# A change to a kernel

A Trainium2 kernel in Tile for eight cores. Each change is traced through the code before it is run; then its result is given, and at the end why.

## The inputs

From the reference program:

~~~python
kernel_name = 'mk_macaron_d1_jaxref_r4_87b581'
_drawn_inputs = setup_float32
def setup_float32(seed: int=0):
    np.random.seed(seed)
    _w = jnp.asarray
    def _L0_attn_setup():
        import jax, jax.numpy as jnp
        import numpy as np
        EPS = 1e-15
        HEAD_DIM = 32
        PAD_VAL = 1.0
        key = jax.random.key(0)
        k1, k2, k3, k4 = jax.random.split(key, 4)
        B, N, C = (2, 1024, 512)
        s = 1.0 / np.sqrt(C).astype(np.float32)
        x = jax.random.normal(k1, (B, N, C), jnp.float32)
        w_qkv = jax.random.normal(k2, (3 * C, C), jnp.float32) * s
        w_proj = jax.random.normal(k3, (C, C), jnp.float32) * s
        b_proj = jax.random.normal(k4, (C,), jnp.float32) * 0.01
        return {'x': x, 'w_qkv': w_qkv, 'w_proj': w_proj, 'b_proj': b_proj}
    _L0_attn_in = _L0_attn_setup()
    def _L0_ffn_setup():
        import jax, jax.numpy as jnp
        import numpy as np
        GROUP_SIZE = 64
        def ternary_quant(w_fp32, g=GROUP_SIZE):
            w = w_fp32.astype(jnp.bfloat16)
            w_g = w.reshape(-1, g)
            scale = jnp.clip(jnp.mean(jnp.abs(w_g), axis=-1, keepdims=True), 1e-08, None)
            q = jnp.clip(jnp.round(w_g / scale), -1, 1)
            w_hat = (q * scale).reshape(w.shape)
            return w + jax.lax.stop_gradient(w_hat - w)
        def rms_norm(x):
            eps = jnp.finfo(x.dtype).eps.astype(jnp.float32)
            xf = x.astype(jnp.float32)
            inv = jax.lax.rsqrt(jnp.mean(xf * xf, axis=-1, keepdims=True) + eps)
            return (xf * inv).astype(x.dtype)
        key = jax.random.key(0)
        k1, k2, k3 = jax.random.split(key, 3)
        B, S, D = (2, 512, 512)
        H = 4 * D
        x = jax.random.normal(k1, (B, S, D), dtype=jnp.float32).astype(jnp.bfloat16)
        w_gate_up = jax.random.normal(k2, (2 * H, D), dtype=jnp.float32) * 0.02
        w_proj = jax.random.normal(k3, (D, H), dtype=jnp.float32) * 0.02
        return {'x': x, 'w_gate_up': w_gate_up, 'w_proj': w_proj}
    _L0_ffn_in = _L0_ffn_setup()
    _d = {'L0_attn_x': _L0_attn_in['x'], 'L0_attn_w_qkv': _L0_attn_in['w_qkv'], 'L0_attn_w_proj': _L0_attn_in['w_proj'], 'L0_attn_b_proj': _L0_attn_in['b_proj'], 'L0_ffn_w_gate_up': _L0_ffn_in['w_gate_up'], 'L0_ffn_w_proj': _L0_ffn_in['w_proj']}
    _x0 = _d['L0_attn_x']
    _d['L0_attn_x'] = jax.random.normal(jax.random.fold_in(jax.random.key(0), 1), (4, 512, 512), dtype=_x0.dtype)
    del _x0
    return _d
def setup_float32(seed=0):
    import zlib
    import numpy as np
    out = dict(_drawn_inputs(seed))
    spreads = {}
    factors = {'L0_attn_b_proj': 6.522}
    for name, (base, spread) in spreads.items():
        noise = np.random.default_rng([zlib.crc32(name.encode()), seed]).standard_normal(out[name].shape)
        drawn = base * np.exp(spread * noise) if base else spread * noise
        out[name] = jnp.asarray(drawn.astype(out[name].dtype))
    for name, factor in factors.items():
        out[name] = (out[name] * factor).astype(out[name].dtype)
    return out
def setup_inputs():
    return {k: jnp.asarray(v).astype(jnp.bfloat16) for k, v in setup_float32(0).items()}
~~~

## The kernel

This version passes the check below.

~~~python
from concourse import bass, mybir
from concourse.libnrt import (
    PhysicalAddress,
    get_dma_mask_from_physical,
    logical_to_physical_core_id,
)
BF = mybir.dt.bfloat16
F32 = mybir.dt.float32
ACT = mybir.ActivationFunctionType
ALU = mybir.AluOpType
ENG = mybir.EngineType
TAIL = [(0, 256), (256, 128), (384, 128)]
PIECES = [(0, 1), (1, 2), (2, 4)]
LN_EPS = 1e-5
RMS_EPS = 1.1920928955078125e-07
DEN_EPS = 1e-15
def input_shard_spec():
    return {
        "L0_attn_x": ("core_a", ("core_b", "hbm"), None),
        "L0_ffn_w_gate_up": (("core_a", "core_b", "hbm"), None),
        "L0_ffn_w_proj": (None, ("core_a", "core_b", "hbm")),
        "L0_attn_w_proj": (("core_b", "hbm"), None),
    }
def _node_core(arm, rank):
    lg = arm.logical - arm.logical % 8 + rank
    return logical_to_physical_core_id(lg, arm.node_id_4, trn_type="TRN2")
def kernel(tc, ins, outs):
    nc = tc.nc
    x = ins["L0_attn_x"][:, :, :].flatten_outer_dims()
    wgu = ins["L0_ffn_w_gate_up"]
    wpf = ins["L0_ffn_w_proj"]
    wqkv = ins["L0_attn_w_qkv"]
    wpa = ins["L0_attn_w_proj"]
    bpa = ins["L0_attn_b_proj"]
    out = outs[0][:, :, :].flatten_outer_dims()
    PE, VE, SE, PO, SP = nc.tensor, nc.vector, nc.scalar, nc.gpsimd, nc.sync
    sb = tc.tile_pool(name="sb", bufs=1)
    wk = tc.tile_pool(name="wk", bufs=2)
    ps = tc.psum_pool(name="ps", bufs=1)
    with sb as sb, wk as wk, ps as ps, tc.manual_schedule():
        wraw = [sb.tile([128, 512], BF, name=f"wraw{i}") for i in range(2)]
        wraw23 = sb.tile([128, 2, 512], BF, name="wraw23")
        wraw += [wraw23[:, 0], wraw23[:, 1]]
        x0 = [sb.tile([128, 512], BF, name=f"x0_{t}") for t in range(2)]
        wpraw = sb.tile([128, 4, 256], BF, name="wpraw")
        awraw = [sb.tile([128, 512], BF, name=f"awraw{j}") for j in range(2)]
        bias_b = sb.tile([128, 512], BF, name="bias_b")
        SP.dma_start(out=x0[0][:], in_=x[0:128, :])
        SP.dma_start(out=wraw[0][:], in_=wgu[0:128, :])
        SP.dma_start(out=x0[1][:], in_=x[128:256, :])
        SP.dma_start(out=wraw[1][:], in_=wgu[128:256, :])
        SP.dma_start(out=wraw23[:], in_=wgu[256:512, :].rearrange("(t p) f -> p t f", p=128))
        SP.dma_start(out=wpraw[:], in_=wpf.rearrange("(t p) h -> p t h", p=128))
        gu_g = [None] + [sb.tile([128, 8, 4, 128], BF, name=f"gug{c}") for c in range(2, 4)]
        g1_g = [sb.tile([128, 8, 2, 128], BF, name=f"g1g{h}") for h in range(2)]
        gu_m = [sb.tile([128, 4, 128], BF, name=f"gum{c}") for c in range(1, 4)]
        g0_g = [sb.tile([128, 8, b - a, 128], BF, name=f"g0g{h}") for h, (a, b) in enumerate(PIECES)]
        g0_m = [sb.tile([128, b - a, 128], BF, name=f"g0m{h}") for h, (a, b) in enumerate(PIECES)]
        wp_g = [sb.tile([128, 8, 512], BF, name=f"wpg{u}") for u in range(2)]
        wp_m = [sb.tile([128, 512], BF, name=f"wpm{u}") for u in range(2)]
        aw_g = [sb.tile([128, 8, 4, 128], BF, name=f"awg{j}") for j in range(2)]
        aw_m = [sb.tile([128, 4, 128], BF, name=f"awm{j}") for j in range(2)]
        kv_a = [sb.tile([128, 4, 4, 33], BF, name=f"kva{t}") for t in range(2)]
        o_g = [sb.tile([128, 8, 512], BF, name="og0")] + [sb.tile([128, 8, 256], BF, name=f"og1{h}") for h in range(2)]
        warm = sb.tile([128, 512], BF, name="warm")
        ones1 = sb.tile([128, 1], BF, name="ones1")
        mhalf = sb.tile([128, 2], F32, name="mhalf")
        dum = sb.tile([128, 1], F32, name="dum")
        vaug = [[sb.tile([128, 8, 33], BF, name=f"vaug{t}{h}") for h in range(2)] for t in range(2)]
        ident_t = sb.tile([128, 128], BF, name="ident")
        blk64_t = sb.tile([128, 128], BF, name="blk64")
        maskh_t = sb.tile([128, 128], BF, name="maskh")
        ident, blk64, maskh = ident_t[:], blk64_t[:], maskh_t[:]
        mask4 = maskh.rearrange("p (h e) -> p h e", e=32)[:, :, 0]
        eps16 = sb.tile([128, 16], F32, name="eps16")
        VE.memset(dum[:], 0.0)
        VE.memset(warm[:], 0.0)
        PO.memset(ident, 1.0)
        PO.affine_select(out=ident, in_=ident, pattern=[[-1, 128]], compare_op=ALU.is_equal, fill=0.0, base=0, channel_multiplier=1)
        VE.memset(blk64, 0.0)
        for h in range(2):
            VE.memset(blk64_t[64 * h : 64 * h + 64, 64 * h : 64 * h + 64], 1.0 / 128.0)
        VE.memset(mhalf[:], -0.5)
        VE.memset(ones1[:], 1.0)
        VE.memset(eps16[:], DEN_EPS)
        VE.memset(maskh, 0.0)
        for h in range(4):
            VE.memset(maskh_t[32 * h : 32 * h + 32, 32 * h : 32 * h + 32], 1.0)
        for t in range(2):
            for h in range(2):
                VE.memset(vaug[t][h][:, :, 32:33], 1.0)
        SE.activation(dum[:], dum[:], ACT.Silu)
        def mm_bank():
            return ps.tile([128, 512], F32, name="mm", tag="mm", bufs=4)
        def tp_bank():
            return ps.tile([128, 4, 128], BF, name="tp", tag="tp", bufs=2)
        def warm_up(n):
            wb = ps.tile([128, 512], F32, name="big", tag="big", bufs=1)
            for _ in range(n):
                PE.matmul(wb[:], lhsT=warm[:, 0:128], rhs=warm[:], start=True, stop=True)
        shared = [t[:] for t in gu_g[1:] + g0_g + g1_g + wp_g + aw_g + kv_a + o_g]
        with tc.collective(replica_groups=[list(range(8))], shared_outs=shared, sems=18) as cc:
            sems = list(cc.sems)
            def gather(dst, src, k):
                inc = cc.remote_dma_broadcast_einops(dst, src, remote_sem=sems[k], repeat="R p f -> S p R f")
                cc.wait_inc(sems[k], inc, acquire=[dst])
            def q_abs(tp, n):
                ab = wk.tile([128, 512], BF, name="q_ab", tag="q_ab", bufs=4)
                SE.activation(ab[:, :n], tp, ACT.Abs, scale=2.0)
                return ab
            def q_sgn(tp, n):
                sg = wk.tile([128, 512], BF, name="q_sg", tag="q_sg", bufs=4)
                SE.activation(sg[:, :n], tp, ACT.Sign)
                return sg
            def q_mean(ab, n):
                S = ps.tile([128, 512], F32, name="big", tag="big", bufs=1)
                PE.matmul(S[:, :n], lhsT=blk64, rhs=ab[:, :n], start=True, stop=True)
                return S
            def q_ops(dst, S, ab, sg, n):
                sc = wk.tile([128, 512], BF, name="q_sc", tag="q_sc", bufs=2)
                u = wk.tile([128, 512], BF, name="q_u", tag="q_u", bufs=2)
                v = wk.tile([128, 512], BF, name="q_v", tag="q_v", bufs=2)
                return [
                    lambda: VE.tensor_scalar(sc[:, :n], S[:, :n], 1e-8, None, ALU.max),
                    lambda: VE.tensor_tensor(u[:, :n], ab[:, :n], sc[:, :n], ALU.is_gt),
                    lambda: VE.tensor_tensor(v[:, :n], sg[:, :n], sc[:, :n], ALU.mult),
                    lambda: VE.tensor_tensor(dst, u[:, :n], v[:, :n], ALU.mult),
                ]
            def q_fin(*a):
                for f in q_ops(*a):
                    f()
            def flat(ap):
                return ap.rearrange("p k n -> p (k n)")
            def gu_T(c, tp=None):
                tp = tp or tp_bank()
                for k in range(4):
                    PE.transpose(tp[:, k], wraw[c][:, 128 * k : 128 * (k + 1)], ident)
                return flat(tp[:])
            def wp_T(u):
                tp = tp_bank()
                for t in range(4):
                    PE.transpose(tp[:, t], wpraw[:, t, 128 * u : 128 * (u + 1)], ident)
                return flat(tp[:])
            def ln_stats(srcs):
                st = wk.tile([128, 2, 6], F32, name="ln_st", tag="ln_st", bufs=4)
                for i, s in enumerate(srcs):
                    VE.bn_stats(st[:, i, :], s)
                return st
            def ln_aggr(st, n):
                mv = wk.tile([128, 2], F32, name="ln_mv", tag="ln_mv", bufs=4)
                VE.bn_aggr(mv[:], st[:, 0:n, :])
                return mv
            def ln_rstd(mv):
                rs = wk.tile([128, 1], F32, name="ln_rs", tag="ln_rs", bufs=4)
                ve = wk.tile([128, 1], F32, name="ln_ve", tag="ln_ve", bufs=4)
                VE.tensor_scalar(ve[:], mv[:, 1:2], LN_EPS, None, ALU.add)
                PO.tensor_tensor(rs[:], ve[:], mhalf[:, 0:1], ALU.pow)
                return rs, ve
            def transpose4(src):
                tp = tp_bank()
                for k in range(4):
                    PE.transpose(tp[:, k], src[:, 128 * k : 128 * (k + 1)], ident)
                return tp
            def gu_w(j, R, k):
                if j == 0:
                    h = min(k, 2)
                    return g0_g[h][:, R, k - h, :], g0_g[h][:, R + 4, k - h, :]
                if j == 1:
                    return g1_g[k // 2][:, R, k % 2, :], g1_g[k // 2][:, R + 4, k % 2, :]
                return gu_g[j - 1][:, R, k, :], gu_g[j - 1][:, R + 4, k, :]
            def wp_w(i):
                j, R = i // 4, i % 4
                return wp_g[j % 2][:, 2 * R + j // 2, :]
            def unit_mm(bank, i, xnT, ks, tok=slice(0, 256), half_w=256, off=0, halves=(0, 1)):
                for h in halves:
                    for k in ks:
                        PE.matmul(
                            bank[:, 256 * h + off : 256 * h + off + half_w],
                            lhsT=gu_w(i // 4, i % 4, k)[h],
                            rhs=xnT[:, k, tok],
                            start=(k == 0 and (h == 0 or len(ks) == 4)),
                            stop=(k == 3),
                            skip_group_check=True,
                        )
            def unit_post(bank, hT_dst, sq_eng=PO, pair=False):
                def view(ap):
                    return ap.rearrange("p (a n) -> p a n", a=2) if pair else ap
                sl = wk.tile([128, 256], BF, name="f_sl", tag="f_sl", bufs=3)
                SE.activation(sl[:], bank[:, 0:256], ACT.Silu)
                VE.tensor_tensor(hT_dst, view(bank[:, 256:512]), view(sl[:]), ALU.mult)
                sq = wk.tile([128, 256], BF, name="f_sq", tag="f_sq", bufs=8)
                sq_eng.tensor_tensor(view(sq[:]), hT_dst, hT_dst, ALU.mult)
                return sq
            def rms_inv(ssp, n):
                iv = wk.tile([128, 2], F32, name="f_iv", tag="f_iv", bufs=4)
                inv = wk.tile([128, 2], F32, name="f_inv", tag="f_inv", bufs=4)
                VE.tensor_scalar(iv[:, :n], ssp, 4.0 / 2048.0, 4.0 * RMS_EPS, ALU.mult, ALU.add)
                PO.tensor_tensor(inv[:, :n], iv[:, :n], mhalf[:, :n], ALU.pow)
                return inv
            def late_loads():
                pid = SP.partition_id()
                for a in range(2):
                    SP.dma_start(out=awraw[0][64 * a : 64 * a + 64, :], in_=wqkv[bass.ds(pid * 64 + 512 * (a + 1), 64), :])
                return pid
            def late_loads2():
                with tc.If(pid < 4) as first:
                    SP.dma_start(out=awraw[1][:], in_=wqkv[bass.ds(pid * 128, 128), :])
                with first.Else():
                    SP.dma_start(out=awraw[1][:], in_=wpa[:, :])
            warm_up(5)
            tps = [tp_bank(), tp_bank()]
            for k in range(4):
                PE.transpose(tps[min(k, 1)][:, k], wraw[0][:, 128 * k : 128 * (k + 1)], ident)
            dmb = mm_bank()
            PE.matmul(dmb[:, 0:256], lhsT=warm[:, 0:128], rhs=warm[:, 0:256], start=True, stop=True)
            pcs = []
            for h, (a, b) in enumerate(PIECES):
                tp, n = flat(tps[min(h, 1)][:, a:b]), 128 * (b - a)
                pcs.append((q_abs(tp, n), q_sgn(tp, n), mm_bank()))
            def piece_mean(h):
                n = 128 * (PIECES[h][1] - PIECES[h][0])
                PE.matmul(pcs[h][2][:, :n], lhsT=blk64, rhs=pcs[h][0][:, :n], start=True, stop=True)
            piece_mean(0)
            tp1 = gu_T(1)
            piece_mean(1)
            piece_mean(2)
            tp2 = gu_T(2)
            tp3 = gu_T(3, ps.tile([128, 4, 128], BF, name="tp3", tag="ss", bufs=1))
            ab1 = q_abs(tp1, 512)
            S1 = q_mean(ab1, 512)
            def piece(h):
                ab, sg, S = pcs[h]
                n = 128 * (PIECES[h][1] - PIECES[h][0])
                return q_ops(flat(g0_m[h][:]), S, ab, sg, n)
            def piece_gather(h):
                gather(g0_g[h][:].rearrange("p R k n -> p R (k n)"), flat(g0_m[h][:]), h)
            ve2 = wk.tile([128, 2, 2], F32, name="ve2", tag="ve2", bufs=1)
            def ve_op(t):
                VE.tensor_scalar(ve2[:, 0, t : t + 1], mv[t][:, 1:2], LN_EPS, None, ALU.add)
                PO.tensor_tensor(ve2[:, 1, t : t + 1], ve2[:, 0, t : t + 1], mhalf[:, 0:1], ALU.pow)
            st, mv = [None, None], [None, None]
            st[0] = ln_stats([x0[0][:]])
            mv[0] = ln_aggr(st[0], 1)
            st[1] = ln_stats([x0[1][:]])
            ve_op(0)
            p = piece(0)
            p[0]()
            mv[1] = ln_aggr(st[1], 1)
            p[1]()
            p[2]()
            ve_op(1)
            p[3]()
            piece_gather(0)
            xn = [wk.tile([128, 512], BF, name="ln_xn", tag="ln_xn", bufs=2) for t in range(2)]
            p = piece(1)
            nb = wk.tile([128, 2], F32, name="ln_nb", tag="ln_nb", bufs=1)
            def normalise(t):
                VE.scalar_tensor_tensor(nb[:, t : t + 1], mv[t][:, 0:1], -1.0, ve2[:, 1, t : t + 1], ALU.mult, ALU.mult)
                SE.activation(xn[t][:], x0[t][:], ACT.Identity, bias=nb[:, t : t + 1], scale=ve2[:, 1, t : t + 1])
            normalise(0)
            p[0]()
            p[1]()
            p[2]()
            normalise(1)
            p[3]()
            piece_gather(1)
            a1 = ab1, q_sgn(tp1, 512)
            p = piece(2)
            c1 = []
            for h in range(2):
                hs = slice(256 * h, 256 * h + 256)
                c1.append(q_ops(flat(gu_m[0][:, 2 * h : 2 * h + 2]), S1[:, hs], a1[0][:, hs], a1[1][:, hs], 256))
            for f in p:
                f()
            piece_gather(2)
            xnT1 = sb.tile([128, 4, 256], BF, name="xnT1")
            def c1_gather(h):
                gather(g1_g[h][:].rearrange("p R k n -> p R (k n)"), flat(gu_m[0][:, 2 * h : 2 * h + 2]), 3 if h == 0 else 15)
            tpx = [ps.tile([128, 4, 128], BF, name="tpx", tag="mm", bufs=4) for _ in range(2)]
            for t in range(2):
                for k in range(4):
                    PE.transpose(tpx[k // 2][:, 2 * (k % 2) + t], xn[t][:, 128 * k : 128 * (k + 1)], ident)
            tpw0 = wp_T(0)
            for k in range(2):
                SE.activation(xnT1[:, k, :], flat(tpx[0][:, 2 * k : 2 * k + 2]), ACT.Copy)
            SE.activation(xnT1[:, 2:4, :].rearrange("p k n -> p (k n)"), flat(tpx[1][:]), ACT.Copy)
            for h in range(2):
                for f in c1[h]:
                    f()
                if h == 0:
                    c1_gather(0)
            VE.memset(awraw[0][:, 0:1], 0.0)
            pid = late_loads()
            c1_gather(1)
            def prep_gu(c):
                tp = gu_T(c)
                return q_act(tp)
            def q_act(tp):
                return q_abs(tp, 512), q_sgn(tp, 512)
            def fin_gu(c, ab, sg, S=None):
                S = S or q_mean(ab, 512)
                q_fin(flat(gu_m[c - 1][:]), S, ab, sg, 512)
                gather(gu_g[c - 1][:].rearrange("p R k n -> p R (k n)"), flat(gu_m[c - 1][:]), c + 2)
            def prep_wp(u):
                tp = wp_T(u)
                return q_abs(tp, 512), q_sgn(tp, 512)
            def fin_wp(u, ab, sg):
                S = q_mean(ab, 512)
                q_fin(wp_m[u][:], S, ab, sg, 512)
                if u == 0:
                    gather(wp_g[0][:], wp_m[0][:], 6)
                else:
                    for h in range(2):
                        hs = slice(256 * h, 256 * h + 256)
                        gather(wp_g[1][:, :, hs], wp_m[1][:, hs], 7 if h == 0 else 16)
            def prep_aw():
                for j in range(2):
                    tp = tp_bank()
                    for k in range(4):
                        PE.transpose(tp[:, k], awraw[j][:, 128 * k : 128 * (k + 1)], ident)
                    SE.activation(aw_m[j][:], tp[:], ACT.Copy)
            def fin_aw():
                for j in range(2):
                    gather(aw_g[j][:].rearrange("p R k n -> p R (k n)"), flat(aw_m[j][:]), 8 if j == 0 else 17)
                VE.memset(bias_b[:, 0:1], 0.0)
                SP.dma_start(out=bias_b[:], in_=bpa[:].unsqueeze(0).to_broadcast([128, 512]))
            hT1 = sb.tile([128, 16, 256], BF, name="hT1")
            ssp = ps.tile([128, 2], F32, name="ss", tag="ss", bufs=1)
            pend = []
            toks = [slice(128 * t, 128 * (t + 1)) for t in range(2)]
            begun = []
            def ss1(kind, sq):
                for a in range(2):
                    t = a if kind is None else kind
                    PE.matmul(ssp[:, t : t + 1], lhsT=sq[:, 128 * a : 128 * (a + 1)], rhs=ones1[:], start=not begun, stop=True, skip_group_check=True)
                    begun.append(1)
            def post1(bank, i):
                pend.append((None, unit_post(bank, hT1[:, i, :])))
                if len(pend) > 4:
                    ss1(*pend.pop(0))
            def pair1(t, i, eng=PO, split=lambda: None, at=2):
                b = mm_bank()
                for a in range(2):
                    for h in range(2):
                        unit_mm(b, i + a, xnT1, range(4), tok=toks[t], half_w=128, off=128 * a, halves=(h,))
                        if 2 * a + h + 1 == at:
                            split()
                pend.append((t, unit_post(b, hT1[:, i : i + 2, toks[t]], eng, True)))
            banks = [mm_bank() for _ in range(4)]
            for i in range(4):
                unit_mm(banks[i], i, xnT1, (0,))
            a2 = q_act(tp2)
            for i in range(4):
                unit_mm(banks[i], i, xnT1, (1,))
            a3 = q_act(tp3)
            S2 = q_mean(a2[0], 512)
            tpw1 = wp_T(1)
            fin_gu(2, *a2, S2)
            VE.memset(awraw[1][:, 0:1], 0.0)
            late_loads2()
            for i in range(4):
                unit_mm(banks[i], i, xnT1, (2, 3))
                post1(banks[i], i)
                if i == 2:
                    S3 = q_mean(a3[0], 512)
            w0 = q_act(tpw0)
            fin_gu(3, *a3, S3)
            w1 = []
            nxt = {5: lambda: (fin_wp(0, *w0), w1.extend(q_act(tpw1)))}
            banks = [mm_bank() for _ in range(4)]
            for i in range(4):
                unit_mm(banks[i], 4 + i, xnT1, (0, 1))
            for i in range(4, 8):
                unit_mm(banks[i - 4], i, xnT1, (2, 3))
                post1(banks[i - 4], i)
                if i in nxt:
                    nxt[i]()
            pair1(0, 8, PO, lambda: fin_wp(1, *w1))
            ss1(*pend.pop(0))
            pair1(0, 10, PO, prep_aw)
            ss1(*pend.pop(0))
            ss1(*pend.pop(0))
            pair1(0, 12)
            fin_aw()
            ss1(*pend.pop(0))
            pair1(0, 14, VE)
            ss1(*pend.pop(0))
            x1 = [sb.tile([128, 512], BF, name=f"x1_{t}") for t in range(2)]
            x1b = [sb.tile([128, 512], BF, name=f"x1b_{t}") for t in range(2)]
            st0 = wk.tile([128, 3, 6], F32, name="ln_st0", tag="ln_st0", bufs=1)
            for h, hs in enumerate((slice(0, 256), slice(256, 384), slice(384, 512))):
                n = hs.stop - hs.start
                op0 = mm_bank()
                for i, u in enumerate([0, 1, 2, 3, 8, 9, 10, 11, 4, 5, 6, 7, 12, 13, 14, 15]):
                    PE.matmul(op0[:, 0:n], lhsT=hT1[:, u, toks[0]], rhs=wp_w(u)[:, hs], start=(i == 0), stop=(i == 15))
                    if h == 0:
                        if i in (1, 4, 7):
                            ss1(*pend.pop(0))
                if h == 0:
                    inv = rms_inv(ssp[:, 0:1], 1)
                VE.scalar_tensor_tensor(x1[0][:, hs], op0[:, 0:n], inv[:, 0:1], x0[0][:, hs], ALU.mult, ALU.add)
                VE.bn_stats(st0[:, h, :], x1[0][:, hs])
            xc = [wk.tile([128, 512], BF, name="ln_xn", tag="ln_xn", bufs=2) for t in range(2)]
            rst = [None, None]
            ept = [None, None]
            xcT = [sb.tile([128, 4, 128], BF, name=f"xcT{t}") for t in range(2)]
            def attn_ln_eps(t, rs, ve):
                rst[t] = rs
                ep = wk.tile([128, 1], F32, name="a_ep", tag="a_ep", bufs=2)
                ept[t] = wk.tile([128, 16], BF, name="a_ept", tag="a_ept", bufs=2)
                PO.tensor_tensor(ep[:], ve[:], rs[:], ALU.mult)
                PO.tensor_scalar(ept[t][:], eps16[:], ep[:], None, ALU.mult)
            def add_bias(t):
                PO.tensor_tensor(x1b[t][:], x1[t][:], bias_b[:], ALU.add)
            def halves_T(src, dst, both, e0=None):
                tps = [tp_bank(), tp_bank()]
                for h in range(2):
                    for k in range(2):
                        PE.transpose(tps[h][:, k], src[:, 128 * (2 * h + k) : 128 * (2 * h + k + 1)], ident)
                if e0 is None:
                    SE.activation(dst[:, 0:2, :], tps[0][:, 0:2], ACT.Copy)
                else:
                    e0.tensor_copy(dst[:, 0:2, :], tps[0][:, 0:2])
                if both:
                    VE.tensor_copy(dst[:, 2:4, :], tps[1][:, 0:2])
                else:
                    SE.activation(dst[:, 2:4, :], tps[1][:, 0:2], ACT.Copy)
            Ksb = sb.tile([128, 2, 512], BF, name="Ksb")
            qT = sb.tile([128, 2, 4, 128], BF, name="qT")
            kvb = [sb.tile([128, 4, 132], BF, name=f"kvb{t}") for t in range(2)]
            on = [sb.tile([128, 512], BF, name=f"on{t}") for t in range(2)]
            outT = [sb.tile([128, 4, 128], BF, name=f"outT{t}") for t in range(2)]
            x2 = [sb.tile([128, 512], BF, name=f"x2_{t}") for t in range(2)]
            xnT2 = [sb.tile([128, 4, 128], BF, name=f"xnT2_{t}") for t in range(2)]
            kps = {}
            vps = {}
            def attn_k(t, ks=(0, 4)):
                if ks[0] == 0:
                    kps[t] = mm_bank()
                kp = kps[t]
                for k in range(*ks):
                    PE.matmul(kp[:], lhsT=xcT[t][:, k, :], rhs=aw_g[0][:, :, k, 0:64], start=(k == 0), stop=(k == 3))
                if ks[1] == 4:
                    SE.activation(Ksb[:, t, :], kp[:], ACT.Relu, scale=rst[t][:])
            def attn_v(t, h, ks=(0, 4)):
                if ks[0] == 0:
                    vps[t] = mm_bank()
                vp = vps[t]
                for k in range(*ks):
                    PE.matmul(vp[:, 0:256], lhsT=xcT[t][:, k, :], rhs=aw_g[0][:, 4 * h : 4 * h + 4, k, 64:128], start=(k == 0), stop=(k == 3))
                if ks[1] < 4:
                    return None
                vv = vp[:, 0:256].rearrange("p (g e) -> p g e", e=32)
                if h == 0:
                    SE.activation(vaug[t][h][:, :, 0:32], vv, ACT.Copy, scale=rst[t][:])
                    return None
                return lambda: VE.tensor_scalar(vaug[t][h][:, :, 0:32], vv, rst[t][:], None, ALU.mult)
            def attn_kvstate(t):
                kvp = ps.tile([128, 4, 33], F32, name="big", tag="big", bufs=1)
                for g in range(4):
                    for h in range(4):
                        hd = 4 * g + h
                        PE.matmul(kvp[32 * h : 32 * h + 32, g, :], lhsT=Ksb[:, t, 32 * hd : 32 * hd + 32], rhs=vaug[t][hd // 8][:, hd % 8, :], start=True, stop=True, skip_group_check=True, tile_position=(0, 32 * h))
                SE.activation(kv_a[t][:, 0], kvp[:], ACT.Copy)
                for arm in tc.SwitchCoreId([ENG.Pool], n=512):
                    me = arm.logical % 8
                    ph = _node_core(arm, me)
                    tot = 0
                    for d in range(1, 4):
                        q = me - me % 4 + (me + d) % 4
                        pq = _node_core(arm, q)
                        pa = PhysicalAddress.from_phys(pq)
                        m = get_dma_mask_from_physical(ph, pq)
                        cc.remote_dma(kv_a[t][:, d], kv_a[t][:, 0], remote_sem=sems[9 + t], pid=pa.pnc, routing_id=pa.rid, dma_engine_mask=m)
                        tot += bin(get_dma_mask_from_physical(pq, ph)).count("1")
                    cc.wait_inc(sems[9 + t], tot, acquire=[kv_a[t][:, 1:4]])
            def attn_q(t):
                for a, n in ((0, 3), (3, 1)):
                    qp = mm_bank()
                    for g in range(n):
                        for k in range(4):
                            PE.matmul(qp[:, 128 * g : 128 * g + 128], lhsT=aw_g[1][:, a + g, k, :], rhs=xcT[t][:, k, :], start=(k == 0), stop=(k == 3))
                    SE.activation(qT[:, t, a : a + n].rearrange("p g n -> p (g n)"), qp[:, 0 : 128 * n], ACT.Relu)
            def attn_state(t):
                s2 = wk.tile([128, 2, 4, 33], BF, name="s2", tag="s2", bufs=2)
                kvc = wk.tile([128, 4, 33], BF, name="kvc", tag="kvc", bufs=2)
                def half(h):
                    gs = slice(2 * h, 2 * h + 2)
                    VE.tensor_tensor(
                        kvb[t][:, gs, 0:128].rearrange("p g (h e) -> p g h e", h=4),
                        kvc[:, gs, 0:32].unsqueeze(2).to_broadcast([128, 2, 4, 32]),
                        maskh.rearrange("p (h e) -> p h e", h=4).unsqueeze(1).to_broadcast([128, 2, 4, 32]),
                        ALU.mult,
                    )
                return [
                    lambda: VE.tensor_tensor(s2[:], kv_a[t][:, 0:2], kv_a[t][:, 2:4], ALU.add),
                    lambda: VE.tensor_tensor(kvc[:], s2[:, 0], s2[:, 1], ALU.add),
                    lambda: VE.tensor_tensor(
                        kvb[t][:, :, 128:132],
                        kvc[:, :, 32:33].to_broadcast([128, 4, 4]),
                        mask4.unsqueeze(1).to_broadcast([128, 4, 4]),
                        ALU.mult,
                    ),
                    lambda: half(0),
                    lambda: half(1),
                ]
            def attn_num(t):
                dnp = ps.tile([128, 16], F32, name="big", tag="big", bufs=1)
                PE.matmul(dnp[:], lhsT=ident, rhs=ept[t][:], start=True, stop=False, skip_group_check=True)
                for g in range(4):
                    PE.matmul(dnp[:, 4 * g : 4 * g + 4], lhsT=qT[:, t, g, :], rhs=kvb[t][:, g, 128:132], start=False, stop=True, skip_group_check=True)
                rc = wk.tile([128, 16], F32, name="a_dn", tag="a_dn", bufs=2)
                VE.reciprocal(rc[:], dnp[:])
                nm = [mm_bank(), mm_bank()]
                for g in range(4):
                    PE.matmul(nm[g // 2][:, 128 * (g % 2) : 128 * (g % 2 + 1)], lhsT=qT[:, t, g, :], rhs=kvb[t][:, g, 0:128], start=True, stop=True)
                for h in range(2):
                    VE.tensor_tensor(
                        on[t][:, 256 * h : 256 * (h + 1)].rearrange("p (h e) -> p h e", e=32),
                        nm[h][:, 0:256].rearrange("p (h e) -> p h e", e=32),
                        rc[:, 8 * h : 8 * h + 8].unsqueeze(2).to_broadcast([128, 8, 32]),
                        ALU.mult,
                    )
            def out_proj(t, inject):
                pp = mm_bank()
                if inject:
                    PE.matmul(pp[:], lhsT=ident, rhs=x1b[t][:], start=True, stop=False)
                for k in range(4):
                    PE.matmul(pp[:], lhsT=outT[t][:, k, :], rhs=aw_g[1][:, 4:8, k, :], start=(k == 0 and not inject), stop=(k == 3))
                return pp
            lst = []
            def x2_add(t, pp):
                VE.tensor_tensor(x2[t][:], pp[:], x1b[t][:], ALU.add)
                lst.append(ln_stats([x2[t][:]]))
            def ln2_fin():
                mv = ln_aggr(lst.pop(), 1)
                return mv, ln_rstd(mv)[0]
            def ln2_norm(t, mv, rs):
                xn = wk.tile([128, 512], BF, name="ln_xn", tag="ln_xn", bufs=2)
                VE.tensor_scalar(xn[:], x2[t][:], mv[:, 0:1], rs[:], ALU.subtract, ALU.mult)
                return xn
            D1 = [slice(0, 256), slice(256, 512)]
            def down1(bank, h, lo, hi):
                n = D1[h].stop - D1[h].start
                for i in range(lo, hi):
                    PE.matmul(bank[:, 0:n], lhsT=hT1[:, i, toks[1]], rhs=wp_w(i)[:, D1[h]], start=(i == 0), stop=(i == 15))
            st1 = wk.tile([128, 2, 6], F32, name="ln_st1", tag="ln_st1", bufs=1)
            def x1_half(bank, h):
                hs = D1[h]
                VE.scalar_tensor_tensor(x1[1][:, hs], bank[:, 0 : hs.stop - hs.start], inv1[:, 0:1], x0[1][:, hs], ALU.mult, ALU.add)
                return lambda: VE.bn_stats(st1[:, h, :], x1[1][:, hs])
            def center(t, mv):
                VE.tensor_scalar(xc[t][:], x1[t][:], mv[:, 0:1], None, ALU.subtract)
            mv0 = ln_aggr(st0, 3)
            center(0, mv0)
            rs0, ve0 = ln_rstd(mv0)
            attn_ln_eps(0, rs0, ve0)
            pair1(1, 8)
            pair1(1, 10, PO, lambda: halves_T(xc[0], xcT[0], True))
            attn_k(0)
            attn_v(0, 0)
            attn_v(0, 1)()
            pair1(1, 12, PO, lambda: attn_kvstate(0), 3)
            attn_q(0)
            def state(t):
                for f in attn_state(t):
                    f()
            pair1(1, 14, PO, lambda: state(0))
            add_bias(0)
            for _ in range(3):
                ss1(*pend.pop(0))
            b0 = mm_bank()
            down1(b0, 0, 0, 4)
            attn_num(0)
            down1(b0, 0, 4, 12)
            tpo = [tp_bank(), tp_bank()]
            for h in range(2):
                for k in range(2):
                    PE.transpose(tpo[h][:, k], on[0][:, 128 * (2 * h + k) : 128 * (2 * h + k + 1)], ident)
            VE.tensor_copy(outT[0][:, 0:2, :], tpo[0][:, 0:2])
            SE.activation(outT[0][:, 2:4, :], tpo[1][:, 0:2], ACT.Copy)
            down1(b0, 0, 12, 14)
            ss1(*pend.pop(0))
            inv1 = rms_inv(ssp[:, 1:2], 1)
            st20 = wk.tile([128, 2, 6], F32, name="ln_st", tag="ln_st", bufs=4)
            pp = [mm_bank(), mm_bank()]
            for h in range(2):
                PE.matmul(pp[h][:, 0:256], lhsT=ident, rhs=x1b[0][:, 256 * h : 256 * h + 256], start=True, stop=False)
            for h in range(2):
                hs = slice(256 * h, 256 * h + 256)
                for k in range(4):
                    PE.matmul(pp[h][:, 0:256], lhsT=outT[0][:, k, :], rhs=aw_g[1][:, 4 + 2 * h : 6 + 2 * h, k, :], start=False, stop=(k == 3))
                VE.bn_stats(st20[:, h, :], pp[h][:, 0:256])
                SE.activation(x2[0][:, hs], pp[h][:, 0:256], ACT.Copy)
            b1 = mm_bank()
            down1(b0, 0, 14, 16)
            down1(b1, 1, 0, 12)
            mv20 = ln_aggr(st20, 2)
            rs20, _ = ln_rstd(mv20)
            bn1 = x1_half(b0, 0)
            xn20 = wk.tile([128, 512], BF, name="ln_xn", tag="ln_xn", bufs=2)
            for h in range(2):
                hs = slice(256 * h, 256 * h + 256)
                VE.tensor_scalar(xn20[:, hs], x2[0][:, hs], mv20[:, 0:1], rs20[:], ALU.subtract, ALU.mult)
            halves_T(xn20, xnT2[0], True)
            down1(b1, 1, 12, 16)
            bn1()
            x1_half(b1, 1)()
            mv1 = ln_aggr(st1, 2)
            center(1, mv1)
            rs1, ve1 = ln_rstd(mv1)
            attn_ln_eps(1, rs1, ve1)
            add_bias(1)
            def send(pieces):
                for arm in tc.SwitchCoreId([ENG.Pool], n=512):
                    me = arm.logical % 8
                    ph = _node_core(arm, me)
                    p0 = _node_core(arm, 0)
                    pa = PhysicalAddress.from_phys(p0)
                    for buf, sem in pieces:
                        if me:
                            cc.remote_dma(buf[:, me], buf[:, 0], remote_sem=sem, pid=pa.pnc, routing_id=pa.rid, dma_engine_mask=get_dma_mask_from_physical(ph, p0))
                        else:
                            tot = sum(bin(get_dma_mask_from_physical(_node_core(arm, q), p0)).count("1") for q in range(1, 8))
                            cc.wait_inc(sem, tot, acquire=[buf[:, 1:8]])
            def store(dst, src):
                with tc.If(pid == 0):
                    for a in range(2):
                        SP.dma_start(out=dst[:, a], in_=src[:, 4 * a : 4 * a + 4, :])
            outv = out.rearrange("(a t b p) f -> t p a b f", a=2, t=2, b=4)
            def gu2(t):
                hT = sb.tile([128, 16, 128], BF, name=f"hT2_{t}")
                ssp = ps.tile([128, 1], F32, name="ss", tag="ss", bufs=1)
                pend = []
                def ss(i, sq):
                    for a in range(2):
                        PE.matmul(ssp[:], lhsT=sq[:, 128 * a : 128 * (a + 1)], rhs=ones1[:], start=False, stop=(i + a == 15), skip_group_check=True)
                def ssq(sq):
                    PE.matmul(ssp[:], lhsT=sq[:], rhs=ones1[:], start=not nq, stop=False, skip_group_check=True)
                    nq.append(1)
                nq = []
                quads = []
                for i in range(0, 16, 2):
                    b = None
                    for a in range(2):
                        if t == 0 and i + a in hooks:
                            hooks[i + a]()
                        b = b or mm_bank()
                        unit_mm(b, i + a, xnT2[t], range(4), tok=slice(0, 128), half_w=128, off=128 * a)
                    if i in (6, 10, 14):
                        (_, p), (_, q) = pend.pop(0), pend.pop(0)
                        sq4 = wk.tile([128, 256], BF, name="f_s4", tag="f_s4", bufs=3)
                        sq2 = wk.tile([128, 128], BF, name="f_s2", tag="f_s2", bufs=2)
                        VE.tensor_tensor(sq4[:], p[:], q[:], ALU.add)
                        VE.tensor_tensor(sq2[:], sq4[:, 0:128], sq4[:, 128:256], ALU.add)
                        quads.append(sq2)
                    elif quads:
                        ssq(quads.pop())
                    pend.append((i, unit_post(b, hT[:, i : i + 2, :].rearrange("p a n -> p (a n)"), VE if i == 14 else PO)))
                return hT, ssp, pend, ss, lambda: ssq(quads.pop())
            hooks = {
                4: lambda: halves_T(xc[1], xcT[1], False),
                5: lambda: attn_k(1),
                6: lambda: (attn_v(1, 0), attn_v(1, 1)()),
                8: lambda: attn_kvstate(1),
                9: lambda: attn_q(1),
                10: lambda: state(1),
                12: lambda: attn_num(1),
                15: lambda: halves_T(on[1], outT[1], False),
            }
            hT, ssp, pend, ss, last = gu2(0)
            pp1 = out_proj(1, False)
            x2_add(1, pp1)
            op = mm_bank()
            for i in range(16):
                PE.matmul(op[:], lhsT=hT[:, i, :], rhs=wp_w(i), start=(i == 0), stop=(i == 15))
                if i == 4:
                    last()
                if i in (5, 8):
                    ss(*pend.pop(0))
                if i == 12:
                    halves_T(ln2_norm(1, *ln2_fin()), xnT2[1], True)
            inv = rms_inv(ssp[:], 1)
            VE.scalar_tensor_tensor(o_g[0][:, 0], op[:], inv[:, 0:1], x2[0][:], ALU.mult, ALU.add)
            send([(o_g[0][:], sems[11])])
            store(outv[0], o_g[0][:])
            hT, ssp, pend, ss, last = gu2(1)
            op = [mm_bank() for _ in TAIL]
            parts = []
            for h, (c, n) in enumerate(TAIL):
                hs = slice(c, c + n)
                for i in range(16):
                    PE.matmul(op[h][:, 0:n], lhsT=hT[:, i, :], rhs=wp_w(i)[:, hs], start=(i == 0), stop=(i == 15))
                    if (h, i) == (0, 6):
                        last()
                    if (h, i) in ((0, 7), (0, 9)):
                        ss(*pend.pop(0))
                if h == 0:
                    inv = rms_inv(ssp[:], 1)
                og = o_g[1 + c // 256]
                part = og[:, :, c % 256 : c % 256 + n]
                VE.scalar_tensor_tensor(part[:, 0], op[h][:, 0:n], inv[:, 0:1], x2[1][:, hs], ALU.mult, ALU.add)
                parts.append((part, sems[12 + h]))
            send(parts)
            for h in range(2):
                store(outv[1][:, :, :, 256 * h : 256 * h + 256], o_g[1 + h][:])
~~~

## The check

Each version is built for the chip and then run in the instruction-level simulator with its race detector on. The run must end, and the outputs must be finite and agree with the reference within bounds. A version can fail by a data race, a semaphore race, a deadlock, NaN or inf, wrong values, a read of memory that it has not written, or a refusal by the build. The simulator fills memory that was never written with NaN and refuses most reads of bytes that still belong to an earlier tile. Tile gives a tile its slot at its first write; tiles of one tag take their slots in the order in which the code first writes them, while other ready work may be reordered; a deadlock over slots is found when the kernel is built.

## Change 1, to the kernel above

~~~diff
--- before.py
+++ after.py
@@ -153,8 +153,8 @@
             def ln_rstd(mv):
                 rs = wk.tile([128, 1], F32, name="ln_rs", tag="ln_rs", bufs=4)
                 ve = wk.tile([128, 1], F32, name="ln_ve", tag="ln_ve", bufs=4)
+                PO.scalar_tensor_tensor(rs[:], mv[:, 1:2], LN_EPS, mhalf[:, 0:1], ALU.add, ALU.pow)
                 VE.tensor_scalar(ve[:], mv[:, 1:2], LN_EPS, None, ALU.add)
-                PO.tensor_tensor(rs[:], ve[:], mhalf[:, 0:1], ALU.pow)
                 return rs, ve
             def transpose4(src):
                 tp = tp_bank()
@@ -236,8 +236,7 @@
                 gather(g0_g[h][:].rearrange("p R k n -> p R (k n)"), flat(g0_m[h][:]), h)
             ve2 = wk.tile([128, 2, 2], F32, name="ve2", tag="ve2", bufs=1)
             def ve_op(t):
-                VE.tensor_scalar(ve2[:, 0, t : t + 1], mv[t][:, 1:2], LN_EPS, None, ALU.add)
-                PO.tensor_tensor(ve2[:, 1, t : t + 1], ve2[:, 0, t : t + 1], mhalf[:, 0:1], ALU.pow)
+                PO.scalar_tensor_tensor(ve2[:, 1, t : t + 1], mv[t][:, 1:2], LN_EPS, mhalf[:, 0:1], ALU.add, ALU.pow)
             st, mv = [None, None], [None, None]
             st[0] = ln_stats([x0[0][:]])
             mv[0] = ln_aggr(st[0], 1)
@@ -565,8 +564,8 @@
             def state(t):
                 for f in attn_state(t):
                     f()
+            add_bias(0)
             pair1(1, 14, PO, lambda: state(0))
-            add_bias(0)
             for _ in range(3):
                 ss1(*pend.pop(0))
             b0 = mm_bank()
@@ -584,14 +583,15 @@
             inv1 = rms_inv(ssp[:, 1:2], 1)
             st20 = wk.tile([128, 2, 6], F32, name="ln_st", tag="ln_st", bufs=4)
             pp = [mm_bank(), mm_bank()]
-            for h in range(2):
-                PE.matmul(pp[h][:, 0:256], lhsT=ident, rhs=x1b[0][:, 256 * h : 256 * h + 256], start=True, stop=False)
-            for h in range(2):
-                hs = slice(256 * h, 256 * h + 256)
+            O0 = [(0, 3), (3, 4)]
+            for p, (a, b) in zip(pp, O0):
+                PE.matmul(p[:, 0 : 128 * (b - a)], lhsT=ident, rhs=x1b[0][:, 128 * a : 128 * b], start=True, stop=False)
+            for h, (a, b) in enumerate(O0):
+                hs, n = slice(128 * a, 128 * b), 128 * (b - a)
                 for k in range(4):
-                    PE.matmul(pp[h][:, 0:256], lhsT=outT[0][:, k, :], rhs=aw_g[1][:, 4 + 2 * h : 6 + 2 * h, k, :], start=False, stop=(k == 3))
-                VE.bn_stats(st20[:, h, :], pp[h][:, 0:256])
-                SE.activation(x2[0][:, hs], pp[h][:, 0:256], ACT.Copy)
+                    PE.matmul(pp[h][:, 0:n], lhsT=outT[0][:, k, :], rhs=aw_g[1][:, 4 + a : 4 + b, k, :], start=False, stop=(k == 3))
+                VE.bn_stats(st20[:, h, :], pp[h][:, 0:n])
+                SE.activation(x2[0][:, hs], pp[h][:, 0:n], ACT.Copy)
             b1 = mm_bank()
             down1(b0, 0, 14, 16)
             down1(b1, 1, 0, 12)
@@ -663,8 +663,7 @@
                 5: lambda: attn_k(1),
                 6: lambda: (attn_v(1, 0), attn_v(1, 1)()),
                 8: lambda: attn_kvstate(1),
-                9: lambda: attn_q(1),
-                10: lambda: state(1),
+                9: lambda: (attn_q(1), state(1)),
                 12: lambda: attn_num(1),
                 15: lambda: halves_T(on[1], outT[1], False),
             }
~~~

### Trace

1. The diff by hunk.
 - `ln_rstd`: one Pool `scalar_tensor_tensor` computes `rs` from `mv[:, 1:2]`, an immediate and `mhalf[:, 0:1]`. The VE add into `ve` stays, now written after it. Tags `ln_rs`, `ln_ve`, 4 slots each.
 - `ve_op`: the same fusion into `ve2[:, 1, t]`. `ve2[:, 0, t]` loses its writer.
 - `add_bias(0)`: moved before `pair1(1, 14, ...)`. Touches `x1b[0]`, `x1[0]`, `bias_b`.
 - Output projection for tile 0: column split 256/256 becomes 384/128 through `O0`. Touches the two `pp` banks, `st20`, `x2[0]`, `aw_g[1]`.
 - Hooks: `state(1)` moves from unit 10 to unit 9, after `attn_q(1)`.

2. Arithmetic of the fused instruction. The kernel's existing form `VE.scalar_tensor_tensor(nb, mv, -1.0, ve2, mult, mult)` fixes the argument order as in0, scalar, in1, op0, op1, and `x1_half` uses it as (bank × inv) + x0. So the new line is (var + 1e-5) pow (-0.5), from `mhalf` filled with -0.5. The old pair computed the same in fp32 with an fp32 intermediate. Operand roles are not swapped: the base is in0 + scalar and the exponent is in1.

3. Is it legal on Pool? Operands are `mv` (F32, `wk`), `mhalf` (F32, `sb`) and `rs` or `ve2` (F32), all in SBUF, all [128, 1], all from partition 0. The Trainium skill page on PSUM bars GpSimd from PSUM only, and none is there. Pool already runs tensor `ALU.pow` in `rms_inv` and a `tensor_scalar` in `attn_ln_eps`. Whether the builder offers the three-operand form on Pool is not shown by any printed line, and the Trainium skill does not say. This stays a residual uncertainty, with no line that points at a refusal.

4. Who writes `mv` before the Pool read? `VE.bn_aggr(mv[:], ...)` precedes both calls: `mv[0]` before `ve_op(0)`, `mv[1]` before `ve_op(1)`. It is a VE to Pool dependency through a tile, which Tile tracks and covers with a semaphore. Previously VE consumed `mv` on its own engine; now Pool does, and the release of a `mv` slot waits for Pool too. `ln_mv` has 4 slots; the writes are mv[0], mv[1], mv0, mv20, mv1 and the last ln2 one. The fifth, mv1, reuses mv[0], whose readers `ve_op(0)` and `normalise(0)` are far earlier on their queues. No cycle.

5. Does anyone read the unwritten `ve2[:, 0, :]`? The readers are in `normalise`: `ve2[:, 1, t : t + 1]` twice, as in1 of the VE op and as `scale` of the SE activation. Index 0 has no reader. The tile gets its slot at the first Pool write. Columns t = 0 and t = 1 are each written before their `normalise`.

6. `ve` in `ln_rstd`: `attn_ln_eps` computes `ve * rs` on Pool for t = 0 and 1. `ve` is still written by VE before the return, so both reads find it. For `rs20, _` and `ln_rstd(mv)[0]` the tile is written and never read. There are four `ln_rstd` calls (mv0, mv20, mv1, ln2 of tile 1) against four slots of each tag, so no reuse occurs.

7. `add_bias(0)` reads `x1[0]`, all three column ranges of which are written by the `VE.scalar_tensor_tensor` loop before `center(0, mv0)`, and `bias_b`, loaded by the DMA in `fin_aw()`. Both precede the new place. On Pool it now follows `attn_kvstate(0)` (send and `wait_inc` on `sems[9]`) and the square of unit pair 12, and precedes the square of pair 14. Can it block Pool against something that needs Pool? Its inputs come from VE writes and an SP load issued earlier, neither waiting on a later Pool instruction. `x1b[0]` has no earlier reader. It closes.

8. The 384/128 split. `O0 = [(0, 3), (3, 4)]`.
 - h = 0: identity matmul writes `pp[0][:, 0:384]` from `x1b[0][:, 0:384]`; then k = 0..3 with rhs `aw_g[1][:, 4:7, k, :]`, that is 3 × 128 = 384 columns; 1536 bytes, within one 2 KiB bank.
 - h = 1: `pp[1][:, 0:128]` from `x1b[0][:, 384:512]`, rhs `aw_g[1][:, 7:8, k, :]`, 128 columns.
 Rows 4..7 of `aw_g[1]` are the four ranks' projection rows, the same total as `4:8` in `out_proj`. Each bank is opened by its own start matmul and closed at k = 3, and they are separate tiles, so one group does not clear the other's bits.

9. Coverage of `x2[0]` and statistics. The SE copies write columns 0:384 and 384:512, together 0:512. The later `VE.tensor_scalar(xn20[:, hs], x2[0][:, hs], ...)` runs with 256-wide halves of its own; the first depends on copy 0, the second on both. Statistics: `bn_stats` now sees 384 and 128 elements. Does `bn_aggr` weigh unequal pieces? `st0` already aggregates 256, 128 and 128, and a six-value record per piece has room for counts, means and spreads; no printed line defines the layout. Even an unweighted merge would average pieces of one random row, the same approximation already made for `st0`, though with a 3:1 weight. The 384 width lies under the 512 that `ln_stats` uses. No wrong value follows.

10. Name shadowing: the new loops bind `p`, `a`, `b`, `h`, `hs`, `n` in the kernel's scope. `p` was the op list of `piece`, already consumed. `ps`, the pool, is not rebound. `gu2` binds its own `p`, `q`, `a`, `b`; `down1`, `x1_half` and `q_ops` have their own `n` or `hs`. `b0` and `b1` are other names. Closed.

11. Hook 9. In `gu2(0)` with i = 8: at a = 0 hook 8 runs `attn_kvstate(1)`, then `b` is taken and unit 8 written; at a = 1 hook 9 runs `attn_q(1)`, taking two `mm` banks, then the five VE ops of `state(1)`, then unit 9. `mm` has four slots: `b`, two for q, one free or in release; q banks are released by SE Relu, ahead of the Silu of pair 8 on SE. No slot waits on a later instruction.

12. Does the earlier VE wait deadlock? `s2` reads `kv_a[1][:, 0:2]` and `[:, 2:4]`, covered by the SE copy into slice 0 and `cc.wait_inc(sems[10], tot, acquire=[kv_a[t][:, 1:4]])` on Pool. A core's send needs `Ksb` and `vaug[1]`, from hooks 5 and 6, the VE part being earlier on VE than `state(1)`. So each core sends without its own `state(1)` finishing, and all three peers' slices arrive. The VE product of pair 8 now queues behind that; Pool's square of pair 8 was already behind the wait. No cycle.

13. Consumers of `state(1)`: `attn_num(1)` at 12 reads `kvb[1]` and `qT[:, 1]`, both written by then. `s2` and `kvc` have two slots for two uses. The VE sums at i = 10 read squares of earlier pairs and follow in order. Semaphore counts are untouched.

14. Weighing: no access lost its writer, no count changed, no slot cycle appeared. The riskiest new access is the Pool read of `mv` in the fused power, closed by `VE.bn_aggr(mv[:], st[:, 0:n, :])`; the only doubt is a refusal of that instruction on Pool. A pass is expected.

Verdict before the run: it passes the check (chance of passing: 80 in 100).

### Result

The version was refused by the build.

~~~text
ValueError: I-239: Engine Pool is invalid for TensorScalarPtr instruction. Must be DVE. A scalar_tensor_tensor runs only on the Vector engine (DVE), and the compiler refuses the program. Use nc.vector.scalar_tensor_tensor
~~~

## Trying a fix

Step 3 left open whether Pool has the three-operand form, and that is the fault: the build's I-239 finds engine Pool invalid for scalar_tensor_tensor. Both `PO.scalar_tensor_tensor` lines, in `ln_rstd` and `ve_op`, use it. Pool's `tensor_scalar` with two immediates keeps one Pool instruction per power.

~~~diff
--- before.py
+++ after.py
@@ -154,5 +154,5 @@
                 rs = wk.tile([128, 1], F32, name="ln_rs", tag="ln_rs", bufs=4)
                 ve = wk.tile([128, 1], F32, name="ln_ve", tag="ln_ve", bufs=4)
-                PO.scalar_tensor_tensor(rs[:], mv[:, 1:2], LN_EPS, mhalf[:, 0:1], ALU.add, ALU.pow)
+                PO.tensor_scalar(rs[:], mv[:, 1:2], LN_EPS, -0.5, ALU.add, ALU.pow)
                 VE.tensor_scalar(ve[:], mv[:, 1:2], LN_EPS, None, ALU.add)
                 return rs, ve
@@ -237,5 +237,5 @@
             ve2 = wk.tile([128, 2, 2], F32, name="ve2", tag="ve2", bufs=1)
             def ve_op(t):
-                PO.scalar_tensor_tensor(ve2[:, 1, t : t + 1], mv[t][:, 1:2], LN_EPS, mhalf[:, 0:1], ALU.add, ALU.pow)
+                PO.tensor_scalar(ve2[:, 1, t : t + 1], mv[t][:, 1:2], LN_EPS, -0.5, ALU.add, ALU.pow)
             st, mv = [None, None], [None, None]
             st[0] = ln_stats([x0[0][:]])
~~~

`attn_ln_eps` already runs a `tensor_scalar` on Pool and `rms_inv` passes two immediates and two operations to that form on the Vector engine, so the patched lines combine printed forms. The value stays (variance + 1e-5) to the power -0.5. The new risk is a refusal of the immediate power on Pool. The refused build hid the run of the 384/128 split and of the earlier `state(1)`; both look closed, so a pass is likely. Chance of passing: 81 in 100.

The patched version was refused by the build.

~~~text
AssertionError: tensor_scalar on nc.gpsimd: op0=add and op1=pow must each be one of bypass, add, subtract, mult, max, min, is_equal, is_gt, is_ge, is_le, is_lt, the Pool engine's TENSOR_SCALAR op set (neuron-cc: NCC_IXCG966 "Instruction engine check failed (Pool)"; a bit-vector op pair is a Vector-engine-only form there, NCC_IBIR766). not_equal and the bit-vector ops run on nc.vector.tensor_scalar; divide, pow, mod and abs_max on neither engine's tensor_scalar
~~~

### A second try, on top of the first

The first fault is gone: the build no longer names `scalar_tensor_tensor`. The first patch fell short, as its replacement was illegal too. The new message says that Pool's `tensor_scalar` takes op0 and op1 from a set that includes add and lacks pow, and that pow is on neither engine's `tensor_scalar`. Both patched lines pass `ALU.add, ALU.pow`, so both are at fault. The working kernel ran pow only as `PO.tensor_tensor` with `mhalf`, as `rms_inv` still does. No single printed form therefore does both operations. A repair can supply the sum from a legal instruction and then this pow. Placing the sum on Pool as well, with add alone, keeps the change's aim that `rs` and `ve2` come from `mv` on Pool with no Vector step between. `ve` is then written there once, and the Vector line goes.

~~~diff
--- before.py
+++ after.py
@@ -154,6 +154,6 @@
                 rs = wk.tile([128, 1], F32, name="ln_rs", tag="ln_rs", bufs=4)
                 ve = wk.tile([128, 1], F32, name="ln_ve", tag="ln_ve", bufs=4)
-                PO.tensor_scalar(rs[:], mv[:, 1:2], LN_EPS, -0.5, ALU.add, ALU.pow)
-                VE.tensor_scalar(ve[:], mv[:, 1:2], LN_EPS, None, ALU.add)
+                PO.tensor_scalar(ve[:], mv[:, 1:2], LN_EPS, None, ALU.add)
+                PO.tensor_tensor(rs[:], ve[:], mhalf[:, 0:1], ALU.pow)
                 return rs, ve
             def transpose4(src):
@@ -237,5 +237,6 @@
             ve2 = wk.tile([128, 2, 2], F32, name="ve2", tag="ve2", bufs=1)
             def ve_op(t):
-                PO.tensor_scalar(ve2[:, 1, t : t + 1], mv[t][:, 1:2], LN_EPS, -0.5, ALU.add, ALU.pow)
+                PO.tensor_scalar(ve2[:, 0, t : t + 1], mv[t][:, 1:2], LN_EPS, None, ALU.add)
+                PO.tensor_tensor(ve2[:, 1, t : t + 1], ve2[:, 0, t : t + 1], mhalf[:, 0:1], ALU.pow)
             st, mv = [None, None], [None, None]
             st[0] = ln_stats([x0[0][:]])
~~~

Add is in the printed Pool set, the one-operation form with `None` stands in `attn_ln_eps`, and the pow is the working kernel's own line. The pow reads what Pool has just written, a dependency that Tile tracks; operands are all [128, 1] on the same partitions. Slot counts do not rise. What remains is a fault hidden by both refusals, in the 384/128 split or the earlier `state(1)`; neither shows one, so a pass is likely. Chance of passing: 90 in 100.

The patched version passed the check.

The pass confirms that Pool takes a `tensor_scalar` with add alone, followed by the `tensor_tensor` pow; the patched version was not run on a chip. The patch cures the fault. It gives up the fusion, with two Pool instructions per power, but keeps the Vector engine out of that step. No other place needs mending. The moved `add_bias(0)`, the 384/128 split and the earlier `state(1)` passed only together.

## Why change 1 failed

The deciding rule comes from the first refusal: a `scalar_tensor_tensor` belongs to the Vector engine alone. The second refusal adds that Pool's `tensor_scalar` has a fixed operation set, with add in it and pow outside, and that the Vector engine's `tensor_scalar` has no pow either. Before the change these lines were protected by the split into two steps: an add as `VE.tensor_scalar`, then the power as a Pool `tensor_tensor`. Values, order and memory play no part.

On a chip. The build refuses this version, so no program exists and nothing reaches a chip.

The trace in hindsight. Step 3 went wrong. It set out the very question, "Whether the builder offers the three-operand form on Pool is not shown by any printed line", and then let it go as "a residual uncertainty". Its support was legality by analogy: Pool runs `PO.tensor_tensor` with `ALU.pow` and `PO.tensor_scalar`, and no operand is in PSUM. Neither covers another instruction kind, and the second refusal shows that neither covers another pairing of kind and operation. The printed kernel gave a warning: every `scalar_tensor_tensor` in it is written on `VE`, in `normalise`, the loop that writes `x1[0]`, `x1_half` and the output sums, while the power alone went to Pool as a separate two-operand step. That pattern is a hint and does not state the rule. Step 14 named the right doubt, but called a pass.

Two smaller slips did not decide the case. Step 12 speaks of Pool "behind the wait", and step 7 lists `wait_inc` on `sems[9]` as something ahead of `add_bias(0)` on Pool; by default `cc.wait_inc` itself executes nothing there, and later accesses to its `acquire` buffers wait.

To carry over. When a change gives an engine an instruction kind, or a kind with an operation, that the kernel never issues there, check that kind and operation together on that engine; other kinds or other operations running there, and operands in legal memory, do not show it. On Pool, `scalar_tensor_tensor` is refused by the build; a `tensor_scalar` with pow is refused there, and by the message on the Vector engine too.
